# A change to a kernel

A Trainium2 kernel in raw Bass. Each change is traced through the code before it is run; then its result is given, and at the end why.

## The inputs

The reference program's inputs, by name, type and shape:

~~~text
L0_attn_x: float32 [8, 512, 128]
L0_attn_q_proj_weight: float32 [128, 128]
L0_attn_k_proj_weight: float32 [128, 128]
L0_attn_v_proj_weight: float32 [128, 128]
L0_attn_o_proj_weight: float32 [128, 128]
L0_ffn_router_w: float32 [64, 128]
L0_ffn_e_bias: float32 [64]
L0_ffn_Wg: float32 [64, 128, 64]
L0_ffn_Wu: float32 [64, 128, 64]
L0_ffn_Wd: float32 [64, 64, 128]
L0_ffn_SWg: float32 [128, 128]
L0_ffn_SWu: float32 [128, 128]
L0_ffn_SWd: float32 [128, 128]
~~~

## The kernel

This version passes the check below. Parts that the changes do not touch are left out, as marked.

~~~python
import math
from contextlib import ExitStack
import concourse.bass as bass
from concourse import mybir
F32 = mybir.dt.float32
F32R = mybir.dt.float32r
BF16 = mybir.dt.bfloat16
ALU = mybir.AluOpType
ACT = mybir.ActivationFunctionType
AX_X = mybir.AxisListType.X
P = 128
B, S, D = 8, 512, 128
NH, C = 16, 8
NT = S // P
E, I = 64, 64
PAIRS = E * I // P
SHARED = 0
# ... lines 18 to 23 stand in the diff
EPS = 1e-5
HG = 4
GROUPS = NH // HG
CHUNKS = 5
PARTS = 3
QK_ROWS = PARTS * PARTS * C
STACK = 96
VW = C + 1
VPAD = NH * VW + 32 - VW
BIG = 3.0e38
FOUND = 1.0e38
HEAD_COLS = 1280
# ... lines 36 to 79 stand in the diff
    return [(kind, n, i) for _, kind, n, i in sorted(out, key=lambda x: x[0])]
def prologue_order():
# ... lines 82 to 87 stand in the diff
LN = ("oproj", "finT")
class Segment:
    def __init__(self, tasks):
        self.tasks = tasks
        self.numbers = {}
        for kinds in (BANK_SM, BANK_O, LN, ("q", "k")) + tuple((k,) for k in {t[0] for t in tasks}):
            here = [t for t in tasks if t[0] in kinds]
            self.numbers[kinds] = {t: n + 1 for n, t in enumerate(here)}
    def nth(self, kinds, task):
        return self.numbers.get(kinds, {}).get(task, 0)
    def total(self, kinds):
        return len(self.numbers.get(kinds, {}))
def build(nc, x, xT, wqT, wkT, wvT, woT, rwT, bias, Wg, Wu, Wd, SWgu, SWd, ident, causal, out):
    x_tok = x.rearrange("(b t p) d -> b p t d", t=NT, p=P)
    out_tok = out.rearrange("(b t p) d -> b p t d", t=NT, p=P)
# ... lines 103 to 112 stand in the diff
    with ExitStack() as ctx:
        def sb(name, shape, dt=F32):
            return ctx.enter_context(nc.sbuf_tensor(name, shape, dt))
        def bank(name):
            return ctx.enter_context(nc.psum_tensor(name, [P, 512], F32))
        sems = []
        def sem(name):
            s = ctx.enter_context(nc.semaphore(name))
            sems.append(s)
            return s
        wg_hi, wg_lo = sb("wg_hi", [P, E * I], F32R), sb("wg_lo", [P, E * I], F32R)
        wu_hi, wu_lo = sb("wu_hi", [P, E * I], F32R), sb("wu_lo", [P, E * I], F32R)
        wd_sb = sb("wd_sb", [P, PAIRS * D])
        sgu_hi, sgu_lo = sb("sgu_hi", [P, 2 * P], F32R), sb("sgu_lo", [P, 2 * P], F32R)
        sd_sb = sb("sd_sb", [P, D])
        wq_sb, wk_sb, wv_sb, wo_sb = (sb(f"w{n}_sb", [P, D]) for n in "qkvo")
        rw_sb = sb("rw_sb", [P, E])
        bias_sb = sb("bias_sb", [P, E])
        id_sb = sb("id_sb", [P, P])
        id_bf = sb("id_bf", [P, P], BF16)
        causal_sb = sb("causal_sb", [P, S], BF16)
# ... lines 134 to 146 stand in the diff
        probs = sb("probs", [P, HG, HEAD_COLS])
        ev = sb("ev", [P, S])
        rden = sb("rden", [P, NT, HG])
        att = sb("att", [P, NT, D])
        y = sb("y", [P, NT, D])
        stats = sb("stats", [P, NT, 6])
        mv = sb("mv", [P, NT, 2])
        var_eps = sb("var_eps", [P, NT])
        rstd = sb("rstd", [P, NT])
        x1 = sb("x1", [P, 2, NT, D])
        x1T = sb("x1T", [P, S])
        th = sb("th", [P, NT, E])
        sfc = sb("sfc", [P, NT * E])
        pair_hi = sb("pair_hi", [P, NT * NG * 4])
        pair_lo = sb("pair_lo", [P, NT * NG * 4])
        quad_a = sb("quad_a", [P, NT * NG * 2])
        quad_b = sb("quad_b", [P, NT * NG * 2])
        gs = sb("gs", [P, NT, NG + TOPG])
        g_top = sb("g_top", [P, NT, 8])
        g_keep = sb("g_keep", [P, NT, 8])
        g_found = sb("g_found", [P, NT, NG + TOPG])
        merge_tmp = sb("merge_tmp", [P, NT * NG * 2])
        g_mask = sb("g_mask", [P, NT, NG])
        e_top = sb("e_top", [P, NT, 8])
        chosen = sb("chosen", [P, NT, E])
        w_sum = sb("w_sum", [P, NT])
# ... lines 173 to 178 left out
        acc, pg, pu, ob = bank("acc"), bank("pg"), bank("pu"), bank("ob")
        sm_bank = bank("sm0"), bank("sm1")
        st_bank = bank("st0"), bank("st1")
        x_in = sem("x_in")
        xtok_in = sem("xtok_in")
        sm_full, sm_free = sem("sm_full"), sem("sm_free")
        ob_full, ob_free = sem("ob_full"), sem("ob_free")
        part1_done = sem("part1_done")
        parts_done = sem("parts_done")
        parts_stored = sem("parts_stored")
        stacked = [sem(f"stacked{g}") for g in range(GROUPS)]
        maxparts_done = sem("maxparts_done")
# ... lines 191 to 193 left out
        var_done, rstd_done, x1_done = sem("var_done"), sem("rstd_done"), sem("x1_done")
        x1hi_done, coef_done = sem("x1hi_done"), sem("coef_done")
# ... lines 196 to 202 left out
        dve_step = sem("dve_step")
# ... lines 204 to 208 left out
        zero_done = sem("zero_done")
        const_done = sem("const_done")
# ... lines 211 to 216 left out
        for half in range(2):
# ... lines 218 to 224 left out
        def after(eng, seg, s, kinds, task, per=1):
            n = seg.nth(kinds, task)
            if n:
                eng.wait_ge(s, n * per)
        def bank_free(eng, seg, s, kinds, task, banks=1):
            n = seg.nth(kinds, task) - banks
            if n > 0:
                eng.wait_ge(s, n)
        def sm_of(seg, task):
            return sm_bank[seg.nth(BANK_SM, task) % 2]
# ... lines 235 to 248 left out
        def _(sp):
            for dst, src in ((wq_sb, wqT), (wk_sb, wkT), (wv_sb, wvT)):
                sp.dma_start(dst[:, :], src).then_inc(wqkv_in, 16)
            def load_chunk(j):
                src, _, _, place, slot = chunks[j]
                if j >= 3:
                    sp.wait_ge(stage_used, j - 1)
                sp.dma_start(place, src).then_inc(stage_in[slot], 16)
            def tasks(seg, base):
                for kind, n, i in seg.tasks:
                    task = (kind, n, i)
                    par = n % 2
                    if kind == "chunk":
                        load_chunk(i)
                        if i == 0:
                            sp.dma_start(id_sb[:, :], ident).then_inc(id_in, 16)
                            sp.dma_start(hid[:, 2, :], causal).then_inc(id_in, 16)
                    if kind == "ld":
                        after(sp, seg, sm_full, BANK_SM, ("v", n - 1, 0))
                        sp.dma_start(xT_sb[:, :], xT[base + n]).then_inc(x_in, 16)
                    if kind == "ldtok":
                        after(sp, seg, ob_free, BANK_O, ("oproj", n - 1, 0))
                        sp.dma_start(xtok_sb[:, :, :], x_tok[base + n]).then_inc(xtok_in, 16)
                    if kind == "v" and seg is PRO and n == 0:
                        for dst, src in small:
# ... lines 274 to 288 stand in the diff
                        after(sp, seg, parts_stored, ("q", "k"), ("k", n, 0), 16 * PARTS * PARTS)
                        after(sp, seg, st_full, ("st",), ("st", n - 1, 3 * (HG * i + HG) - 1))
                        hs = slice(HG * i, HG * i + HG)
                        for stack, dram in ((q_stack, q_rows_dram), (k_stack, k_rows_dram)):
                            sp.dma_start(stack[0:QK_ROWS, hs, :], dram[hs].rearrange("h a b c t -> (a b c) h t"))\
                                .then_inc(stacked[i], 16)
                    if kind == "mT":
                        after(sp, seg, sm_free, BANK_SM, (kind, n, i))
                        dst = q_stack[QK_ROWS:QK_ROWS + PARTS, HG * i:HG * i + HG, :]
                        sp.dma_start(dst.rearrange("p h (t q) -> p (h t) q", q=P), max_rows[:, :])\
                            .then_inc(maxrows_in[i], 16)
                    if kind == "coefT":
                        after(sp, seg, ob_free, BANK_O, task)
                        sp.dma_start(coef_dram[par], coef_T[:, par, :]).then_inc(coef_stored, 16)
                    if kind == "c":
                        after(sp, seg, coef_stored, ("coefT",), ("coefT", n, 0), 16)
                        before = ("h", n, 2 * i - 2) if i >= 2 else ("h", n - 1, UNITS - 3 + 2 * i)
                        after(sp, seg, h_done, ("h",), before)
                        src = coef_dram[par, 4 * i:4 * i + 4].rearrange("(e j) t -> e (j t)", e=2)
                        sp.dma_start(coef_b[:, i % 2, :, :].rearrange("p j t -> p (j t)"),
                                     src.unsqueeze(0).to_broadcast([I, 2, 2 * S])).then_inc(c_in[i % 2], 16)
                    if kind == "finx":
                        after(sp, seg, out_ready, ("finx",), (kind, n, i))
                        sp.dma_start(out_tok[base + n], out_sb[:, :, :]).then_inc(out_stored, 16)
            def finish(seg, last=False):
                if seg is PRO:
                    sp.wait_ge(w_in, 16 * (len(small) + 1))
                for s, kinds, per in ((x_in, ("ld",), 16), (xtok_in, ("ldtok",), 16),
                                      (parts_stored, ("q", "k"), 16 * PARTS * PARTS),
                                      (coef_stored, ("coefT",), 16), (out_stored, ("finx",), 16)):
                    if seg.total(kinds):
                        sp.wait_ge(s, seg.total(kinds) * per)
                for g in range(GROUPS):
                    for s, kind, per in ((stacked[g], "rs", 16 * 2), (maxrows_in[g], "mT", 16)):
                        many = sum(t[0] == kind and t[2] == g for t in seg.tasks)
                        if many:
                            sp.wait_ge(s, many * per)
                if last:
                    return
                sp.wait_ge(seg_done, 4)
                sp.sem_clear(range(sems[0].num, sems[-1].num + 1))
                sp.sem_clear(seg_done)
                sp.sem_inc(seg_go, 1)
                sp.wait_ge(seg_ack, 4)
                sp.sem_clear(seg_go)
                sp.sem_clear(seg_ack)
# ... lines 335 to 342 left out
        def _(pe):
# ... lines 344 to 347 left out
            def tasks(seg, base):
                for kind, n, i in seg.tasks:
                    task = (kind, n, i)
                    par = n % 2
# ... lines 352 to 358 left out
                    if kind == "mx" and seg is PRO and (n, i) == (0, 0):
                        pe.wait_ge(const_done, CONSTS)
                        pe.wait_ge(zero_done, 3)
                        pe.wait_ge(w_in, 16 * len(small))
                    if kind in ("q", "k"):
                        after(pe, seg, x_in, ("ld",), ("ld", n, 0), 16)
# ... lines 365 to 371 left out
                    if kind == "mx":
                        h, part = divmod(i, 3)
                        if i % (3 * HG) == 0 and seg.nth(("rs",), ("rs", n, h // HG)):
                            pe.wait_ge(stacked[h // HG], 16 * 2 * group_nth(seg, "rs", n, h // HG))
                        col = 0
                        for qb in MX_PARTS[part]:
                            wide = (qb + 1) * P
                            mm = pe.matmul(sm[:, col:col + wide], q_stack[0:QK_ROWS, h, qb * P:(qb + 1) * P],
                                           k_stack[0:QK_ROWS, h, 0:wide], start=True, stop=True)
# ... lines 381 to 387 stand in the diff
                    if kind == "st":
                        h, part = divmod(i, 3)
                        if i % (3 * HG) == 0 and seg.nth(("mT",), ("mT", n, h // HG)):
                            pe.wait_ge(maxrows_in[h // HG], 16 * group_nth(seg, "mT", n, h // HG))
                        bank_free(pe, seg, exp_done, ("st",), task, banks=2)
                        col = 0
                        for kb in ST_PARTS[part]:
                            wide = S - kb * P
                            mm = pe.matmul(st_bank[i % 2][:, col:col + wide], k_stack[:, h, kb * P:(kb + 1) * P],
                                           q_stack[:, h, kb * P:S], start=True, stop=True)
                            col += wide
                        mm.then_inc(st_full, 1)
                    if kind == "pv":
                        after(pe, seg, probs_ready, ("mask",), ("mask", n, HG * i + HG - 1))
                        after(pe, seg, sm_free, BANK_SM, ("v", n, 0))
                        for kb in range(NT):
                            wide = S - kb * P
                            for j in range(HG):
                                c0 = (HG * i + j) * VW
                                mm = pe.matmul(ob[32 * j:32 * j + 32, kb * P:S], v_sb[:, par, kb, c0:c0 + 32],
# ... lines 408 to 431 left out
                    if kind == "g":
# ... lines 433 to 435 left out
                        hi, lo = (sgu_hi[:, 0:P], sgu_lo[:, 0:P]) if i == SHARED else (wg_hi[:, w], wg_lo[:, w])
                        split_products(pg, hi, lo, par).then_inc(g_full, 1)
                    if kind == "u":
                        bank_free(pe, seg, b_done, ("u",), task)
                        w = slice((i - 1) * P, i * P)
                        hi, lo = (sgu_hi[:, P:2 * P], sgu_lo[:, P:2 * P]) if i == SHARED else (wu_hi[:, w], wu_lo[:, w])
                        split_products(pu, hi, lo, par).then_inc(u_full, 1)
                    if kind == "d":
                        if i == SHARED:
                            after(pe, seg, b_done, ("b",), ("b", n, i))
                            after(pe, seg, acc_free, ("fin",), ("fin", n - 1, 0))
# ... lines 447 to 449 left out
                        pe.matmul(acc[:, :], w, hid[:, i % 3, :], start=(i == 0), stop=(i == UNITS - 1))\
                            .then_inc(d_full, 1)
            run(pe, tasks)
        @block.scalar
        def _(act):
            def tasks(seg, base):
                for kind, n, i in seg.tasks:
                    task = (kind, n, i)
                    par = n % 2
                    if kind == "chunk":
                        _, hi, _, place, slot = chunks[i]
                        act.wait_ge(stage_in[slot], 32 if i >= 3 else 16)
# ... lines 462 to 471 stand in the diff
                        if seg is PRO and (n, i) == (0, 0):
                            act.wait_ge(stage_used, CHUNKS)
                        if part == 0 and h % HG == 0:
                            before = ("pv", n, h // HG - 1) if h else ("pv", n - 1, GROUPS - 1)
                            after(act, seg, ob_full, BANK_O, before)
                        wide = sum(S - kb * P for kb in ST_PARTS[part])
                        at = KB_AT[ST_PARTS[part][0]]
                        act.activation(probs[:, h % HG, at:at + wide], st_bank[i % 2][:, 0:wide], ACT.Exp,
                                       scale=C ** -0.5).then_inc(exp_done, 1)
                    if kind in ("pv", "attT"):
                        after(act, seg, ob_full, BANK_O, task)
                        act.activation(ev[:, :], ob[:, :], ACT.Copy).then_inc(ob_free, 1)
                    if kind == "x1T":
                        after(act, seg, ob_full, BANK_O, task)
                        act.activation(x1T[:, :], ob[:, :], ACT.Copy)
                        after(act, seg, u_full, ("u",), ("u", n - 2, UNITS - 1))
                        act.activation(x1_hi[:, par, :], ob[:, :], ACT.Copy).then_inc(x1hi_done, 1)
                    if kind == "router":
                        after(act, seg, ob_full, BANK_O, task)
                        act.activation(th[:, :, :].rearrange("p t e -> p (t e)"), ob[:, 0:NT * E], ACT.Tanh,
                                       scale=0.5).then_inc(ob_free, 1)
                    if kind == "coefT":
                        after(act, seg, ob_full, BANK_O, task)
                        after(act, seg, coef_stored, ("coefT",), ("coefT", n - 2, 0), 16)
                        act.activation(coef_T[:, par, :], ob[0:E, :], ACT.Copy).then_inc(ob_free, 1)
                    if kind == "g":
                        after(act, seg, g_full, ("g",), task)
                        before = ("d", n, i - 3) if i >= 3 else ("d", n - 1, UNITS + i - 3)
                        after(act, seg, d_full, ("d",), before)
                        act.activation(hid[:, i % 3, :], pg[:, :], ACT.Tanh, scale=0.5).then_inc(tanh_done, 1)
                    if kind == "fin":
                        after(act, seg, d_full, ("d",), ("d", n, UNITS - 1))
                        after(act, seg, ob_full, BANK_O, ("finT", n - 1, 0))
                        act.activation(ffn_T[:, :], acc[:, :], ACT.Copy).then_inc(acc_free, 1)
            run(act, tasks)
        @block.gpsimd
        def _(pool):
            pool.memset(k_stack[64:STACK, :, :], 1.0).then_inc(zero_done, 1)
            pool.wait_ge(zero_done, 1)
            pool.memset(q_stack[64:STACK, :, :], 0.0).then_inc(zero_done, 1)
            pool.wait_ge(zero_done, 2)
            pool.memset(v_sb[:, :, :, :], 0.0).then_inc(zero_done, 1)
            def tasks(seg, base):
                for kind, n, i in seg.tasks:
                    task = (kind, n, i)
                    if kind == "mask":
                        after(pool, seg, exp_done, ("st",), ("st", n, 3 * i + 2))
                        blocks = probs[:, i % HG, :].rearrange("p (a b) -> p a b", b=P)
                        for diagonal in (blocks[:, 0:5:4, :], blocks[:, 7:9, :]):
# ... lines 521 to 528 stand in the diff
                        after(pool, seg, b_done, ("b",), ("b", n, i))
                        half, j = divmod(i - 1, 2)
                        many = sum(t[0] == "c" and (t[1], t[2]) <= (n, half) and t[2] % 2 == half % 2
                                   for t in seg.tasks)
                        if many and seg.nth(("c",), ("c", n, half)):
                            pool.wait_ge(c_in[half % 2], 16 * many)
                        pool.tensor_tensor(hid[:, i % 3, :], hid[:, i % 3, :], coef_b[:, half % 2, j, :], ALU.mult)\
                            .then_inc(h_done, 1)
            run(pool, tasks)
# ... lines 538 to 626 stand in the diff
                    if kind == "chunk":
                        _, hi, lo, place, _ = chunks[i]
                        dve.wait_ge(stage_hi, i + 1)
# ... lines 630 to 641 stand in the diff
                        dst = v_sb[:, par, :, 0:NH * VW].rearrange("p t (h e) -> p t h e", e=VW)[:, :, :, 0:C]
                        dve.tensor_copy(dst, sm_of(seg, task)[:, :].rearrange("p (t h c) -> p t h c", t=NT, c=C))\
                            .then_inc(sm_free, 1)
                    if kind == "mx":
                        h, part = divmod(i, 3)
                        after(dve, seg, sm_full, BANK_SM, task)
                        col = 0
                        for qb in MX_PARTS[part]:
                            wide = (qb + 1) * P
                            last = dve.tensor_tensor_reduce(
# ... lines 652 to 669 stand in the diff
                        if seg.nth(("mT",), before):
                            dve.wait_ge(maxrows_in[before[2]], 16 * group_nth(seg, *before))
                        dve.tensor_copy(max_rows[:, :], sm_of(seg, task)[0:PARTS * HG * NT, 0:P // 2].bitcast(BF16))\
                            .then_inc(sm_free, 1)
# ... lines 674 to 686 stand in the diff
                        after(dve, seg, x1hi_done, ("x1T",), task)
                        dve.tensor_tensor(x1_lo[:, par, :], ob[:, :], x1_hi[:, par, :].bitcast(F32),
                                          ALU.subtract).then_inc(ob_free, 1)
# ... lines 690 to 696 stand in the diff
                                                 ALU.add, ALU.mult).then_inc(a_done, 1)
                    if kind == "b":
                        after(dve, seg, a_done, ("a",), ("a", n, i))
                        after(dve, seg, u_full, ("u",), ("u", n, i))
                        if i == SHARED:
                            ins = dve.scalar_tensor_tensor(hid[:, i % 3, :], hid[:, i % 3, :], 0.5, pu[:, :],
                                                           ALU.mult, ALU.mult)
                        else:
# ... lines 705 to 711 stand in the diff
            run(dve, tasks)
def kernel(**inputs):
    import numpy as np
    import concourse.bacc as bacc
    from concourse.bass_utils import run_bass_kernel_spmd
    a = {k.removeprefix("L0_attn_").removeprefix("L0_ffn_"): np.asarray(v) for k, v in inputs.items()}
    quads = {k: a[k].reshape(E // 4, 2, 2, *a[k].shape[1:]) for k in ("Wg", "Wu", "Wd")}
    arrays = {
        "x": a["x"].reshape(B * S, D),
# ... lines 721 to 723 left out
        "Wg": quads["Wg"].transpose(3, 0, 2, 4, 1).reshape(D, E * I),
        "Wu": quads["Wu"].transpose(3, 0, 2, 4, 1).reshape(D, E * I),
# ... lines 726 to 728 left out
        "causal": np.where(np.arange(S)[None, :] > np.arange(P)[:, None] + S - P, -BIG, 0.0).astype(np.float32),
# ... lines 730 to 738 left out
~~~

## The check

Each version is built for the chip and then run in the instruction-level simulator with its race detector on. The run must end, and the outputs must be finite and agree with the reference within bounds. A version can fail by a data race, a semaphore race, a deadlock, NaN or inf, wrong values, a read of memory that it has not written, or a refusal by the build. The simulator fills memory that was never written with NaN and refuses most reads of bytes that still belong to an earlier tile.

## Change 1, to the kernel above

~~~diff
--- before.py
+++ after.py
@@ -18,6 +18,7 @@
 UNITS = PAIRS + 1
 NG = 8
 GE = E // NG
+TK_STEPS = 20
 CONSTS = 4
 TOPG, TOPK = 4, 8
 ROUTE_SCALE = 2.5
@@ -36,44 +37,55 @@
 KB_AT = (0, 512, 1024, 896)
 ST_PARTS = ((0,), (1, 3), (2,))
 MX_PARTS = ((0, 1), (2,), (3,))
-def attention_places(max_at, st_at, pace, proj_at, stack_at, tail_at):
-    out = [(proj_at - 4, "ld", 0), (proj_at, "q", 0), (proj_at + 1, "k", 0), (proj_at + 2, "v", 0),
+def attention_places(max_at, st_at, pace, proj_at, stack_at, tail_at, tk_pace):
+    out = [(proj_at - 3.4, "ld", 0), (proj_at, "q", 0), (proj_at + 1, "k", 0), (proj_at + 2, "v", 0),
            (tail_at - 4, "ldtok", 0)]
+    for step in range(2):
+        out += [(proj_at + 0.5 + 0.4 * step, "qsplit", step),
+                (proj_at + 1.5 + 0.4 * step, "ksplit", step)]
     for g in range(GROUPS):
-        first, last = HG * g * pace, HG * (g + 1) * pace
+        last = HG * (g + 1) * pace
         out += [(stack_at[g] + 0.02, "rs", g),
-                (max_at + last - 0.15 * pace, "mn", g), (max_at + last + 0.15 * pace, "mT", g),
-                (st_at + last + 0.1 * pace, "pv", g), (st_at + last + 0.47 * pace, "ot", g)]
+                (max_at + last + 0.42 * pace, "mT", g),
+                (st_at + last + 0.1 * pace, "pv", g), (st_at + last + 0.42 * pace, "ot", g),
+                (st_at + last + 0.54 * pace, "on", g)]
+        for step in range(4):
+            out.append((max_at + last + (0.12 * step - 0.12) * pace, "mn", 4 * g + step))
     for h in range(NH):
         for part, off in enumerate((0.05, 0.33, 0.55)):
             out.append((max_at + (h + off) * pace, "mx", 3 * h + part))
         for part, off in enumerate((0.2, 0.45, 0.7)):
             out.append((st_at + (h + off) * pace, "st", 3 * h + part))
         out.append((st_at + (h + 0.72) * pace, "mask", h))
-    for after_tail, kind, i in ((0.1, "attT", 0), (1.1, "oproj", 0), (2.1, "x1", 0), (2.8, "x1T", 0),
-                                (3.7, "router", 0), (4.1, "tk", 0), (4.6, "tk", 1), (5.1, "tk", 2),
-                                (5.6, "tk", 3), (6.4, "coefT", 0)):
+    for after_tail, kind, i in ((0.1, "attT", 0), (1.1, "oproj", 0), (1.4, "ln", 0), (1.6, "ln", 1),
+                                (1.8, "ln", 2), (2.15, "x1", 0), (2.8, "x1T", 0), (3.7, "router", 0)):
         out.append((tail_at + after_tail, kind, i))
+    for step in range(TK_STEPS):
+        out.append((tail_at + 4.1 + tk_pace * step, "tk", step))
+    out.append((tail_at + 4.4 + tk_pace * TK_STEPS, "coefT", 0))
     return out
-STEADY = attention_places(-52, -42, 2, -58, (-55, -54, -52, -44), -8)
-PACKED = {0: attention_places(5, 12, 1, 0, (2.1, 2.2, 2.3, 2.4), 29),
-          1: attention_places(23, 31, 1, 14, (19, 23, 24.1, 28.1), 60)}
+STEADY = attention_places(-54, -43, 2, -60, (-57, -56.8, -51.9, -43.9), -10, 0.27)
+PACKED = {0: attention_places(5, 12, 1, 0, (2.1, 2.2, 2.3, 2.4), 29, 0.15),
+          1: attention_places(23, 31, 1, 14, (19, 23, 24.1, 28.1), 60, 0.15)}
+CHUNK_AT = (-3, 3, 5.5, 7.5, 9.5)
+BEYOND = 2.5
 def moe_places():
     out = []
     for u in range(UNITS):
         out += [(u, "g", u), (u + 0.25, "u", u), (u + 0.3, "a", u), (u + 0.55, "b", u),
-                (u + 1.8, "d", u)]
+                (u + 2.2, "d", u)]
         if u != SHARED:
             out.append((u + 0.6, "h", u))
     for j in range(PAIRS // 2):
         out.append((2 * j - 1.35 if j else -0.9, "c", j))
-    out += [(UNITS + 0.9, "fin", 0), (UNITS + 1.3, "finT", 0), (UNITS + 2.3, "finx", 0)]
+    out += [(UNITS + 1.25, "fin", 0), (UNITS + 1.7, "finT", 0), (UNITS + 1.8, "ln", 3),
+            (UNITS + 2.1, "ln", 4), (UNITS + 2.4, "ln", 5), (UNITS + 2.8, "finx", 0)]
     return out
 def order(first_step, last_step, batches):
     out = []
     for n in batches:
         for at, kind, i in STEADY:
-            if first_step <= math.floor(n + at / UNITS) <= last_step:
+            if first_step <= math.floor(n + (at - BEYOND) / UNITS) <= last_step:
                 out.append((n * UNITS + at, kind, n, i))
         if first_step <= n <= last_step:
             out += [(n * UNITS + at, kind, n, i) for at, kind, i in moe_places()]
@@ -82,6 +94,7 @@
     here = set(order(-2, -1, range(B)))
     out = [(at, kind, n, i) for n in PACKED for at, kind, i in PACKED[n] if (kind, n, i) in here]
     assert len(out) == len(here)
+    out += [(at, "chunk", 0, j) for j, at in enumerate(CHUNK_AT)]
     return [(kind, n, i) for _, kind, n, i in sorted(out, key=lambda x: x[0])]
 BANK_SM = ("q", "k", "v", "mx", "mT")
 BANK_O = ("pv", "ot", "attT", "oproj", "x1T", "router", "coefT", "finT")
@@ -103,10 +116,7 @@
     q_rows_dram = nc.dram_tensor("q_rows_dram", [NH, PARTS, PARTS, C, S], BF16).ap()
     k_rows_dram = nc.dram_tensor("k_rows_dram", [NH, PARTS, PARTS, C, S], BF16).ap()
     coef_dram = nc.dram_tensor("coef_dram", [2, E, S], F32).ap()
-    chunk_tasks = [("chunk", 0, j) for j in range(CHUNKS)]
-    PRO = Segment(chunk_tasks[0:1] + prologue_order())
-    at = PRO.tasks.index(("v", 0, 0)) + 1
-    PRO = Segment(PRO.tasks[:at] + chunk_tasks[1:] + PRO.tasks[at:])
+    PRO = Segment(prologue_order())
     BODY = Segment(order(0, 1, range(B)))
     EPI = Segment(order(6, 7, range(B)))
     BODY_RUNS = (B - 2) // 2
@@ -134,13 +144,13 @@
         half_power = sb("half_power", [P, NT])
         xT_sb = sb("xT_sb", [P, S])
         xtok_sb = sb("xtok_sb", [P, NT, D])
-        qk_parts = sb("qk_parts", [P, PARTS, S], BF16)
+        qk_parts = sb("qk_parts", [P, 2, PARTS, S], BF16)
         rest = sb("rest", [P, S])
         q_stack = sb("q_stack", [STACK, NH, S], BF16)
         k_stack = sb("k_stack", [STACK, NH, S], BF16)
         v_sb = sb("v_sb", [P, 2, NT, VPAD])
         max_out = sb("max_out", [P, 2, S], BF16)
-        row_max = sb("row_max", [P, HG, NT])
+        row_max = sb("row_max", [P, 2, HG, NT])
         max_rest = sb("max_rest", [P, HG * NT])
         max_parts = sb("max_parts", [P, PARTS, HG * NT], BF16)
         max_rows = sb("max_rows", [PARTS * HG * NT, P], BF16)
@@ -274,15 +284,16 @@
                             sp.dma_start(dst[:, :], src).then_inc(w_in, 16)
                     if kind == "mn" and seg is PRO and (n, i) == (0, 0):
                         sp.dma_start(wd_sb[:, :], Wd).then_inc(w_in, 16)
-                    if kind in ("q", "k"):
-                        after(sp, seg, parts_done, ("q", "k"), (kind, n, i))
+                    if kind in ("qsplit", "ksplit") and i == 1:
+                        kind = kind[0]
+                        after(sp, seg, parts_done, ("q", "k"), (kind, n, 0))
                         for g in range(GROUPS):
                             if seg.nth(("rs",), ("rs", n - 1, g)):
                                 sp.wait_ge(stacked[g], 16 * 2 * group_nth(seg, "rs", n - 1, g))
                         for p in range(PARTS):
                             for other in range(PARTS):
                                 dst = q_rows_dram[:, p, other] if kind == "q" else k_rows_dram[:, other, p]
-                                sp.dma_start(dst, qk_parts[:, p, :]).then_inc(parts_stored, 16)
+                                sp.dma_start(dst, qk_parts[:, kind == "k", p, :]).then_inc(parts_stored, 16)
                     if kind == "rs" and seg is PRO and (n, i) == (0, 0):
                         sp.wait_ge(zero_done, 3)
                     if kind == "rs":
@@ -381,7 +392,7 @@
                             col += wide
                         mm.then_inc(sm_full, 1)
                     if kind == "mT":
-                        after(pe, seg, maxparts_done, ("mn",), ("mn", n, i))
+                        after(pe, seg, maxparts_done, ("mT",), task)
                         pe.transpose(sm[0:PARTS * HG * NT, 0:P // 2].bitcast(BF16),
                                      max_parts[:, :, :].rearrange("p a b -> p (a b)"), id_bf[:, :])\
                             .then_inc(sm_full, 1)
@@ -462,10 +473,8 @@
                         act.activation(hi, place, ACT.Copy).then_inc(stage_hi, 1)
                     if kind in ("q", "k"):
                         after(act, seg, sm_full, BANK_SM, task)
-                        many = seg.nth(("q", "k"), task) - 1
-                        if many:
-                            act.wait_ge(parts_stored, 16 * PARTS * PARTS * many)
-                        act.activation(qk_parts[:, 0, :], sm_of(seg, task)[:, :], ACT.Copy).then_inc(part1_done, 1)
+                        after(act, seg, parts_stored, ("q", "k"), ("k", n - 1, 0), 16 * PARTS * PARTS)
+                        act.activation(qk_parts[:, kind == "k", 0, :], sm_of(seg, task)[:, :], ACT.Copy).then_inc(part1_done, 1)
                     if kind == "st":
                         h, part = divmod(i, 3)
                         after(act, seg, st_full, ("st",), task)
@@ -521,8 +530,8 @@
                             ins = pool.affine_select(out=diagonal, in_=diagonal, compare_op=ALU.is_ge, fill=0.0,
                                                      base=0, pattern=[[0, 2], [1, P]], channel_multiplier=-1)
                         ins.then_inc(probs_ready, 1)
-                    if kind in LN:
-                        after(pool, seg, var_done, LN, task)
+                    if kind == "ln" and i % 3 == 2:
+                        after(pool, seg, var_done, LN, ("oproj" if i == 2 else "finT", n, 0))
                         pool.tensor_tensor(rstd[:, :], var_eps[:, :], half_power[:, :], ALU.pow)\
                             .then_inc(rstd_done, 1)
                     if kind == "h":
@@ -538,89 +547,115 @@
         @block.vector
         def _(dve):
             steps = [0]
-            def done(ins):
+            last_of = {}
+            def done(ins, chain):
                 steps[0] += 1
                 ins.then_inc(dve_step, 1)
-                dve.wait_ge(dve_step, steps[0])
+                last_of[chain] = steps[0]
+            def ready(chain):
+                if chain in last_of:
+                    dve.wait_ge(dve_step, last_of[chain])
             dve.memset(half_power[:, :], -0.5).then_inc(const_done, 1)
             dve.memset(gs[:, :, NG:NG + TOPG], -BIG)
-            done(dve.memset(g_keep[:, :, TOPG:8], -BIG))
+            dve.memset(g_keep[:, :, TOPG:8], -BIG)
             dve.wait_ge(id_in, 32)
             dve.tensor_copy(id_bf[:, :], id_sb[:, :]).then_inc(const_done, 1)
             dve.tensor_copy(causal_sb[:, :], hid[:, 2, :]).then_inc(const_done, 1)
-            dve.wait_ge(zero_done, 3)
-            for par in range(2):
-                ones = v_sb[:, par, :, 0:NH * VW].rearrange("p t (h e) -> p t h e", e=VW)[:, :, :, C]
-                last = dve.memset(ones, 1.0)
-            last.then_inc(const_done, 1)
-            def norm_stats(seg, task, summed):
+            def add_residual(seg, task, x_in):
                 after(dve, seg, ob_full, BANK_O, task)
                 dve.tensor_tensor(y[:, :, :].rearrange("p t d -> p (t d)"), ob[:, :],
-                                  summed.rearrange("p t d -> p (t d)"), ALU.add).then_inc(ob_free, 1)
-                dve.wait_ge(ob_free, seg.nth(BANK_O, task))
-                for t in range(NT):
-                    last = dve.bn_stats(stats[:, t, :], y[:, t, :])
-                done(last)
-                for t in range(NT):
-                    last = dve.bn_aggr(mv[:, t, :], stats[:, t, :])
-                done(last)
-                dve.tensor_scalar(var_eps[:, :], mv[:, :, 1], EPS, None, ALU.add).then_inc(var_done, 1)
+                                  x_in.rearrange("p t d -> p (t d)"), ALU.add).then_inc(ob_free, 1)
+            def norm_step(seg, i, task):
+                if i == 0:
+                    after(dve, seg, ob_free, BANK_O, task)
+                    for t in range(NT):
+                        last = dve.bn_stats(stats[:, t, :], y[:, t, :])
+                    done(last, "ln")
+                elif i == 1:
+                    ready("ln")
+                    for t in range(NT):
+                        last = dve.bn_aggr(mv[:, t, :], stats[:, t, :])
+                    done(last, "ln")
+                else:
+                    ready("ln")
+                    dve.tensor_scalar(var_eps[:, :], mv[:, :, 1], EPS, None, ALU.add).then_inc(var_done, 1)
             def normalise(seg, task, dst, s):
                 after(dve, seg, rstd_done, LN, task)
                 for t in range(NT):
                     last = dve.tensor_scalar(dst[:, t, :], y[:, t, :], mv[:, t, 0:1], rstd[:, t:t + 1],
                                              ALU.subtract, ALU.mult)
                 last.then_inc(s, 1)
-            def group_scores():
-                done(dve.tensor_scalar(th[:, :, :], th[:, :, :], 0.5, 0.5, ALU.mult, ALU.add))
-                done(dve.tensor_tensor(sfc[:, :].rearrange("p (t e) -> p t e", t=NT), th[:, :, :],
-                                       bias_sb[:, :].unsqueeze(1).to_broadcast([P, NT, E]), ALU.add))
-                a, b = (sfc[:, :].rearrange("p (g e) -> p g e", e=2)[:, :, j] for j in range(2))
-                dve.tensor_tensor(pair_hi[:, :], a, b, ALU.max)
-                done(dve.tensor_tensor(pair_lo[:, :], a, b, ALU.min))
-            def merge(n_in, hi, lo, hi_out, lo_out, both):
-                h = [hi[:, 0:n_in].rearrange("p (g e) -> p g e", e=2)[:, :, j] for j in range(2)]
-                l = [lo[:, 0:n_in].rearrange("p (g e) -> p g e", e=2)[:, :, j] for j in range(2)]
-                m = n_in // 2
-                dve.tensor_tensor(both[:, 0:m], l[0], l[1], ALU.max)
-                dve.tensor_tensor(hi_out[:, 0:m], h[0], h[1], ALU.max)
-                done(dve.tensor_tensor(lo_out[:, 0:m], h[0], h[1], ALU.min))
-                done(dve.tensor_tensor(lo_out[:, 0:m], lo_out[:, 0:m], both[:, 0:m], ALU.max))
-            def keep_groups():
-                merge(NT * NG * 4, pair_hi, pair_lo, quad_a, quad_b, merge_tmp)
-                merge(NT * NG * 2, quad_a, quad_b, pair_hi, pair_lo, merge_tmp)
-                done(dve.tensor_tensor(gs[:, :, 0:NG], pair_hi[:, 0:NT * NG].rearrange("p (t g) -> p t g", t=NT),
-                                       pair_lo[:, 0:NT * NG].rearrange("p (t g) -> p t g", t=NT), ALU.add))
+            sfc_groups = sfc[:, :].rearrange("p (g e) -> p g e", e=GE)
+            def pairs_of(ap, many):
+                both = ap[:, 0:many].rearrange("p (g e) -> p g e", e=2)
+                return both[:, :, 0], both[:, :, 1]
+            def merge(many, hi, lo, hi_out, lo_out):
+                m = many // 2
+                dve.tensor_tensor(merge_tmp[:, 0:m], *pairs_of(lo, many), ALU.max)
+                dve.tensor_tensor(hi_out[:, 0:m], *pairs_of(hi, many), ALU.max)
+                return dve.tensor_tensor(lo_out[:, 0:m], *pairs_of(hi, many), ALU.min)
+            def merge_rest(many, lo_out):
+                m = many // 2
+                return dve.tensor_tensor(lo_out[:, 0:m], lo_out[:, 0:m], merge_tmp[:, 0:m], ALU.max)
+            def each_tile(f):
                 for t in range(NT):
-                    last = dve.max(g_top[:, t, :], gs[:, t, 0:NG])
-                done(last)
-                done(dve.tensor_copy(g_keep[:, :, 0:TOPG], g_top[:, :, 0:TOPG]))
-            def keep_experts():
-                for t in range(NT):
-                    last = dve.match_replace(g_found[:, t, :], g_keep[:, t, :], gs[:, t, :], BIG)
-                done(last)
-                done(dve.tensor_scalar(g_mask[:, :, :], g_found[:, :, 0:NG], FOUND, None, ALU.is_ge))
-                done(dve.tensor_tensor(sfc[:, :].rearrange("p (g e) -> p g e", e=GE),
-                                       sfc[:, :].rearrange("p (g e) -> p g e", e=GE),
-                                       g_mask[:, :, :].rearrange("p t g -> p (t g)").unsqueeze(2)
-                                       .to_broadcast([P, NT * NG, GE]), ALU.mult))
-                for t in range(NT):
-                    last = dve.max(e_top[:, t, :], sfc[:, t * E:(t + 1) * E])
-                done(last)
-                for t in range(NT):
-                    last = dve.match_replace(chosen[:, t, :], e_top[:, t, :], sfc[:, t * E:(t + 1) * E], BIG)
-                done(last)
-            def coefficients(seg, n):
-                done(dve.scalar_tensor_tensor(chosen[:, :, :], chosen[:, :, :], FOUND, th[:, :, :],
-                                              ALU.is_ge, ALU.mult))
-                done(dve.reduce_sum(w_sum[:, :], chosen[:, :, :], AX_X))
-                done(dve.tensor_scalar(w_sum[:, :], w_sum[:, :], 1e-20, None, ALU.add))
-                done(dve.reciprocal(w_sum[:, :], w_sum[:, :]))
-                dve.scalar_tensor_tensor(chosen[:, :, :], chosen[:, :, :], 0.5 * ROUTE_SCALE,
-                                         w_sum[:, :].unsqueeze(2).to_broadcast([P, NT, E]),
-                                         ALU.mult, ALU.mult).then_inc(coef_done, 1)
+                    last = f(t)
+                return last
+            def routing_step(i):
+                last = None
+                if i == 0:
+                    last = dve.tensor_scalar(th[:, :, :], th[:, :, :], 0.5, 0.5, ALU.mult, ALU.add)
+                elif i == 1:
+                    last = dve.tensor_tensor(sfc[:, :].rearrange("p (t e) -> p t e", t=NT), th[:, :, :],
+                                             bias_sb[:, :].unsqueeze(1).to_broadcast([P, NT, E]), ALU.add)
+                elif i == 2:
+                    dve.tensor_tensor(pair_hi[:, :], *pairs_of(sfc, NT * E), ALU.max)
+                    last = dve.tensor_tensor(pair_lo[:, :], *pairs_of(sfc, NT * E), ALU.min)
+                elif i == 3:
+                    last = merge(NT * E // 2, pair_hi, pair_lo, quad_a, quad_b)
+                elif i == 4:
+                    last = merge_rest(NT * E // 2, quad_b)
+                elif i == 5:
+                    last = merge(NT * E // 4, quad_a, quad_b, pair_hi, pair_lo)
+                elif i == 6:
+                    last = merge_rest(NT * E // 4, pair_lo)
+                elif i == 7:
+                    last = dve.tensor_tensor(gs[:, :, 0:NG], pair_hi[:, 0:NT * NG].rearrange("p (t g) -> p t g", t=NT),
+                                             pair_lo[:, 0:NT * NG].rearrange("p (t g) -> p t g", t=NT), ALU.add)
+                elif i == 8:
+                    last = each_tile(lambda t: dve.max(g_top[:, t, :], gs[:, t, 0:NG]))
+                elif i == 9:
+                    last = dve.tensor_copy(g_keep[:, :, 0:TOPG], g_top[:, :, 0:TOPG])
+                elif i == 10:
+                    last = each_tile(lambda t: dve.match_replace(g_found[:, t, :], g_keep[:, t, :], gs[:, t, :], BIG))
+                elif i == 11:
+                    last = dve.tensor_scalar(g_mask[:, :, :], g_found[:, :, 0:NG], FOUND, None, ALU.is_ge)
+                elif i == 12:
+                    last = dve.tensor_tensor(sfc_groups, sfc_groups, g_mask[:, :, :].rearrange("p t g -> p (t g)")
+                                             .unsqueeze(2).to_broadcast([P, NT * NG, GE]), ALU.mult)
+                elif i == 13:
+                    last = each_tile(lambda t: dve.max(e_top[:, t, :], sfc[:, t * E:(t + 1) * E]))
+                elif i == 14:
+                    last = each_tile(lambda t: dve.match_replace(chosen[:, t, :], e_top[:, t, :],
+                                                                 sfc[:, t * E:(t + 1) * E], BIG))
+                elif i == 15:
+                    last = dve.scalar_tensor_tensor(chosen[:, :, :], chosen[:, :, :], FOUND, th[:, :, :],
+                                                    ALU.is_ge, ALU.mult)
+                elif i == 16:
+                    last = dve.reduce_sum(w_sum[:, :], chosen[:, :, :], AX_X)
+                elif i == 17:
+                    last = dve.tensor_scalar(w_sum[:, :], w_sum[:, :], 1e-20, None, ALU.add)
+                elif i == 18:
+                    last = dve.reciprocal(w_sum[:, :], w_sum[:, :])
+                else:
+                    dve.scalar_tensor_tensor(chosen[:, :, :], chosen[:, :, :], 0.5 * ROUTE_SCALE,
+                                             w_sum[:, :].unsqueeze(2).to_broadcast([P, NT, E]),
+                                             ALU.mult, ALU.mult).then_inc(coef_done, 1)
+                    return
+                done(last, "tk")
             def tasks(seg, base):
-                steps[0] = steps[0] if seg is PRO else 0
+                steps[0] = 0
+                last_of.clear()
                 for kind, n, i in seg.tasks:
                     task = (kind, n, i)
                     par = n % 2
@@ -630,12 +665,24 @@
                         dve.tensor_tensor(lo, place, hi.bitcast(F32), ALU.subtract).then_inc(stage_used, 1)
                     if kind in ("q", "k"):
                         after(dve, seg, part1_done, ("q", "k"), task)
-                        nth = seg.nth(BANK_SM, task)
-                        dve.tensor_tensor(rest[:, :], sm_of(seg, task)[:, :], qk_parts[:, 0, :], ALU.subtract).then_inc(sm_free, 1)
-                        dve.wait_ge(sm_free, nth)
-                        done(dve.tensor_copy(qk_parts[:, 1, :], rest[:, :]))
-                        dve.tensor_tensor(qk_parts[:, 2, :], rest[:, :], qk_parts[:, 1, :], ALU.subtract)\
-                            .then_inc(parts_done, 1)
+                        bank_free(dve, seg, parts_done, ("q", "k"), task)
+                        dve.tensor_tensor(rest[:, :], sm_of(seg, task)[:, :], qk_parts[:, kind == "k", 0, :],
+                                          ALU.subtract).then_inc(sm_free, 1)
+                    if kind in ("qsplit", "ksplit"):
+                        parts = qk_parts[:, kind == "ksplit"]
+                        if i == 0:
+                            after(dve, seg, sm_free, BANK_SM, (kind[0], n, 0))
+                            done(dve.tensor_copy(parts[:, 1, :], rest[:, :]), kind)
+                        else:
+                            ready(kind)
+                            dve.tensor_tensor(parts[:, 2, :], rest[:, :], parts[:, 1, :], ALU.subtract)\
+                                .then_inc(parts_done, 1)
+                    if kind == "v" and seg is PRO and n == 0:
+                        dve.wait_ge(zero_done, 3)
+                        for half in range(2):
+                            ones = v_sb[:, half, :, 0:NH * VW].rearrange("p t (h e) -> p t h e", e=VW)[:, :, :, C]
+                            last = dve.memset(ones, 1.0)
+                        last.then_inc(const_done, 1)
                     if kind == "v":
                         after(dve, seg, sm_full, BANK_SM, task)
                         after(dve, seg, ob_full, BANK_O, ("pv", n - 2, GROUPS - 1))
@@ -652,18 +699,26 @@
                                 out=max_out[:, seg.nth(BANK_SM, task) % 2, col:col + wide],
                                 in0=sm_of(seg, task)[:, col:col + wide], in1=causal_sb[:, S - wide:S],
                                 scale=1.0, scalar=-BIG, op0=ALU.add, op1=ALU.max,
-                                accum_out=row_max[:, h % HG, qb:qb + 1])
+                                accum_out=row_max[:, h // HG % 2, h % HG, qb:qb + 1])
                             col += wide
                         last.then_inc(sm_free, 1)
                     if kind == "mn":
-                        after(dve, seg, sm_free, BANK_SM, ("mx", n, 3 * (HG * i + HG) - 1))
-                        rm = row_max[:, :, :].rearrange("p h t -> p (h t)")
-                        done(dve.tensor_scalar(max_parts[:, 0, :], rm, -1.0, None, ALU.mult))
-                        done(dve.scalar_tensor_tensor(max_rest[:, :], rm, -1.0, max_parts[:, 0, :],
-                                                      ALU.mult, ALU.subtract))
-                        done(dve.tensor_copy(max_parts[:, 1, :], max_rest[:, :]))
-                        dve.tensor_tensor(max_parts[:, 2, :], max_rest[:, :], max_parts[:, 1, :], ALU.subtract)\
-                            .then_inc(maxparts_done, 1)
+                        g, step = divmod(i, 4)
+                        rm = row_max[:, g % 2, :, :].rearrange("p h t -> p (h t)")
+                        if step == 0:
+                            after(dve, seg, sm_free, BANK_SM, ("mx", n, 3 * (HG * g + HG) - 1))
+                            done(dve.tensor_scalar(max_parts[:, 0, :], rm, -1.0, None, ALU.mult), "mn")
+                        elif step == 1:
+                            ready("mn")
+                            done(dve.scalar_tensor_tensor(max_rest[:, :], rm, -1.0, max_parts[:, 0, :],
+                                                          ALU.mult, ALU.subtract), "mn")
+                        elif step == 2:
+                            ready("mn")
+                            done(dve.tensor_copy(max_parts[:, 1, :], max_rest[:, :]), "mn")
+                        else:
+                            ready("mn")
+                            dve.tensor_tensor(max_parts[:, 2, :], max_rest[:, :], max_parts[:, 1, :],
+                                              ALU.subtract).then_inc(maxparts_done, 1)
                     if kind == "mT":
                         after(dve, seg, sm_full, BANK_SM, task)
                         before = ("mT", n, i - 1) if i else ("mT", n - 1, GROUPS - 1)
@@ -674,13 +729,18 @@
                     if kind == "ot":
                         after(dve, seg, ob_full, BANK_O, task)
                         o = ob[:, :].rearrange("p (t j e) -> p t j e", j=HG, e=32)
-                        done(dve.reciprocal(rden[:, :, :], o[:, :, :, C]))
+                        done(dve.reciprocal(rden[:, :, :], o[:, :, :, C]), "on")
+                    if kind == "on":
+                        ready("on")
+                        o = ob[:, :].rearrange("p (t j e) -> p t j e", j=HG, e=32)
                         dst = att[:, :, i * HG * C:(i + 1) * HG * C].rearrange("p t (j c) -> p t j c", c=C)
                         dve.tensor_tensor(dst, o[:, :, :, 0:C], rden[:, :, :].unsqueeze(3)
                                           .to_broadcast([P, NT, HG, C]), ALU.mult).then_inc(ob_free, 1)
                     if kind == "oproj":
                         after(dve, seg, xtok_in, ("ldtok",), ("ldtok", n, 0), 16)
-                        norm_stats(seg, task, xtok_sb[:, :, :])
+                        add_residual(seg, task, xtok_sb[:, :, :])
+                    if kind == "ln":
+                        norm_step(seg, i % 3, ("oproj" if i < 3 else "finT", n, 0))
                     if kind == "x1":
                         normalise(seg, ("oproj", n, 0), x1[:, par], x1_done)
                     if kind == "x1T":
@@ -690,7 +750,9 @@
                     if kind == "tk":
                         if i == 0:
                             after(dve, seg, ob_free, BANK_O, ("router", n, 0))
-                        (group_scores, keep_groups, keep_experts, lambda: coefficients(seg, n))[i]()
+                        else:
+                            ready("tk")
+                        routing_step(i)
                     if kind == "a":
                         after(dve, seg, tanh_done, ("g",), ("g", n, i))
                         dve.scalar_tensor_tensor(hid[:, i % 3, :], hid[:, i % 3, :], 1.0, pg[:, :],
@@ -705,7 +767,7 @@
                             ins = dve.tensor_tensor(hid[:, i % 3, :], hid[:, i % 3, :], pu[:, :], ALU.mult)
                         ins.then_inc(b_done, 1)
                     if kind == "finT":
-                        norm_stats(seg, task, x1[:, par])
+                        add_residual(seg, task, x1[:, par])
                     if kind == "finx":
                         after(dve, seg, out_stored, ("finx",), ("finx", n - 1, 0), 16)
                         normalise(seg, ("finT", n, 0), out_sb, out_ready)
~~~

### Trace

1. Hunks, in the diff's order.
- `TK_STEPS = 20` is added.
- The placement tables are rewritten: `qsplit`, `ksplit`, `on`, `ln`, four `mn` steps per group and twenty `tk` steps. STEADY moves to (-54, -43, 2, -60, ..., -10, 0.27), `d`/`fin` move later, and `BEYOND` appears.
- `chunk` tasks join the sorted prologue.
- `qk_parts` and `row_max` gain a dimension of 2.
- SP stores parts at `qsplit`/`ksplit` step 1. PE `mT` waits by its own number. ACT `q`/`k` waits on the previous batch's `k` store. Pool `pow` moves to `ln`.
- DVE `done` stops waiting, and `ready(chain)` waits instead. The DVE bodies are split up, and the ones memset moves to `v`.

2. Constants. `PAIRS = 64 * 64 // 128` = 32 and `UNITS` = 33. In BODY and EPI the sort key is `n * UNITS + at`, and every engine walks `seg.tasks` in the sorted order.

3. Query: does the q/k split keep `rest` and `qk_parts` safe? DVE order is q (0), qsplit 0 (0.5), qsplit 1 (0.9), k (1), ksplit 0 (1.5), ksplit 1 (1.9). Before overwriting `rest`, k runs `bank_free(dve, seg, parts_done, ("q", "k"), task)`. As task 2 it waits for `parts_done >= 1`, which `qsplit` 1 increments. `qsplit` 0 reads `rest` after `after(dve, seg, sm_free, BANK_SM, (kind[0], n, 0))`. ACT's next write of either half waits for both stores of n-1 (288). The Q and K halves are separate, so these accesses are ordered.

4. Row maxima. Group g writes `row_max[:, g % 2]`. `mn` steps lie at last-0.24, last, last+0.24 and last+0.48, and `mT` at last+0.84. The first `mx` of the next group (last+0.1) writes the other half. Step 0 waits on `sm_free` for the group's last `mx`, and steps 1 to 3 wait through `ready("mn")`. `maxparts_done` rises once per group, at step 3; PE waits on the number of `mT`, also one per group. Is any group cut by a segment? The cut is at `at` = -30.5. Group 2's `mn` starts at -54+24-0.24 = -30.24, so all four steps and `mT` 2 fall on one side. The counts agree.

5. `ot`/`on`: `ob_free` now comes from `on`, at +0.54*pace after `ot` at +0.42*pace. `ready("on")` orders the read of `rden`. For group 3 these are -10.16 and -9.92, before `attT` at -9.9, so DVE releases `ob` before the next bank user. This closes.

6. Initial memsets. `gs` and `g_keep` are set with no increment of their own, but later DVE work increments `const_done` and `dve_step`, and the Trainium skill calls the Vector queue strict FIFO. `tk` 10 waits on a step issued far later. `CONSTS` = 4 is met by `half_power`, `id_bf`, `causal_sb` and the ones memset at `v` (0,0), at place 2. PE needs it only at `mx` (0,0), place 5.05. The prologue does not stall there.

7. Prologue chunks at -3, 3, 5.5, 7.5, 9.5. `st` (0,0) lies at 12.2, and ACT waits `stage_used` for all 5 before writing `probs`. Chunks 3 and 4 wait on SP for `stage_used` 2 and 3, raised by DVE chunks 1 and 2, which precede them in the list. The staging places are left out.

8. Routing chain, steady. `tk` step s lies at -10+4.1+0.27*s: step 0 at -5.9, step 1 at -5.63, step 10 at -3.2, step 19 at -0.77. Each step after 0 waits through `ready("tk")`. The last increments `coef_done`. `coefT` is placed at `tail_at + 4.4 + tk_pace * TK_STEPS` = -10+4.4+5.4 = -0.2. Formerly it was -8+6.4 = -1.6.

9. Query: who needs the coefficients, and where does that task stand? `out.append((2 * j - 1.35 if j else -0.9, "c", j))` puts `c` 0 at -0.9, `c` 1 at 0.65 and `c` 15 at 28.65. So `c` 0 now comes before `coefT` of its own batch; formerly -1.6 preceded -0.9.

10. Are both in one segment? BODY is `order(0, 1, ...)`. For n=1, `coefT` gives floor(1 + (-0.2-2.5)/33) = floor(0.918) = 0, inside. MoE tasks of n=1 are in since 0 <= 1 <= 1. Keys: `c` (1,0) = 32.1, `coefT` (1,0) = 32.8. For batch 0, `coefT` is in PRO (36.4 there), so `c` (0,0) in BODY finds `nth` 0 and does not wait. Batch 2's `coefT` has floor(1.918) = 1, so it is in BODY while its `c` tasks are not. Batch 1 is therefore the pair that matters.

11. SP at `c` (1,0) runs `after(sp, seg, coef_stored, ("coefT",), ("coefT", n, 0), 16)`. `coefT` (1,0) is the first `coefT` in BODY, so the wait is `coef_stored >= 16`. The only printed increment is `sp.dma_start(coef_dram[par], coef_T[:, par, :]).then_inc(coef_stored, 16)`, in SP's own `coefT` task, key 32.8, after the wait. `coef_stored` is zero in this segment: `finish` of PRO clears the range and no earlier `coefT` is in BODY. SP waits for a DMA that it would issue itself later.

12. Can another engine free it? ACT can copy `coef_T` and raise `ob_free`, but the store is issued on SP alone. SP's `c` 0 needs the full 16, with no other source. Pool then stops at `h` (1,1) on `c_in`, and PE, ACT and DVE stop behind it. The first BODY pass never ends. EPI would repeat this with batch 7: keys 7*33-0.9 and 7*33-0.2.

13. Remaining places. `ln` 0 to 2 lie at -8.6, -8.4, -8.2 and `x1` at -7.85. `ln` 3 to 5 lie at 34.8, 35.1, 35.4 and `finx` at 35.8, that is 1.8 to 2.8 of the next batch, apart from the other `ln` use of `y`. Pool's `pow` follows DVE's `var_done` under the same LN numbering. The ends of PE, ACT, Pool and DVE segments are left out, so whether late `dve_step` increments are drained before the clear is not judged; every printed chain is consumed by a later step.

14. Weighing: the prologue shows no printed fault, and the first BODY pass meets a self-wait on SP that does not depend on timing. The forecast is a hang at `c` (1,0), with SP waiting for `coef_stored` 16.

Verdict before the run: it deadlocks (chance of passing: 3 in 100).

### Result

The version deadlocked.

~~~text
DeadlockException: Deadlock detected!
simulate(): machine quiescent with 34 timeline(s) still parked — deadlock:
  core 0 I-1823: parked on SemWait { wait: SyncWait { sync_type: semaphore, id: 135, ant_name: Some("h_done"), wait_mode: sem_ge_imm, wait_value: Some(33), wait_reg: None }, receive_overhead_ns: 29 }
  core 0 I-279: parked on SemWait { wait: SyncWait { sync_type: semaphore, id: 126, ant_name: Some("coef_stored"), wait_mode: sem_ge_imm, wait_value: Some(16), wait_reg: None }, receive_overhead_ns: 0 }
  core 0 I-3855: parked on SemWait { wait: SyncWait { sync_type: semaphore, id: 118, ant_name: Some("st_full"), wait_mode: sem_ge_imm, wait_value: Some(50), wait_reg: None }, receive_overhead_ns: 8 }
  core 0 I-4577: parked on SemWait { wait: SyncWait { sync_type: semaphore, id: 127, ant_name: Some("c_in0"), wait_mode: sem_ge_imm, wait_value: Some(144), wait_reg: None }, receive_overhead_ns: 35 }
[cut]
~~~

## Trying a fix

Steps 9 to 11 found it: `coef_stored` 16 is SP at `c` (1,0). Pool's `c_in0` 144 is that ninth even load, and `h_done` 33 is `h` (1,1). `c` 0 must sort after `coefT` at -0.2; moving it leaves the routing and bank order untouched.

~~~diff
--- before.py
+++ after.py
@@ -78,5 +78,5 @@
             out.append((u + 0.6, "h", u))
     for j in range(PAIRS // 2):
-        out.append((2 * j - 1.35 if j else -0.9, "c", j))
+        out.append((2 * j - 1.35 if j else -0.1, "c", j))
     out += [(UNITS + 1.25, "fin", 0), (UNITS + 1.7, "finT", 0), (UNITS + 1.8, "ln", 3),
             (UNITS + 2.1, "ln", 4), (UNITS + 2.4, "ln", 5), (UNITS + 2.8, "finx", 0)]
~~~

`c` (1,0) now has key 32.9, behind `coefT` (1,0) at 32.8, so SP issues the store before it waits; EPI follows the same order. `c` 0 still precedes `c` 1 at 0.65 and `h` 1 at 1.6, and its guard, `h` 30 of the batch before, lies at -2.4. No count changes. The remaining risk is a race or bound in work that the first BODY pass never reached, or in left-out lines. Chance of passing: 87 in 100.

The patched version passed the check.

The run confirms the reordering: the first body pass and the epilogue end with sound values, in the simulator only, as the patched version was not run on a chip. The patch cures the fault and adds no wait. It gives up only the earlier place of the `c` 0 load, which now follows its batch's store, as before the change. A smaller steady `tk_pace`, below 0.235, would also put `coefT` before -0.9.

## Why change 1 failed

The deciding rule comes from the code: an engine cannot pass a wait whose only increment stands later in its own stream. In the passing kernel the placement -1.6 of `coefT` before -0.9 protected `SP`. Batch 0 escapes in the body because its `coefT` is in the prologue. A chip would hang too (not run), since the Trainium skill gives each engine one instruction stream.

The trace in hindsight. The forecast of a hang was right, by the real cause. Steps 9 to 12 decided it and hold.

Step 4 has one false statement: "Step 0 waits on `sm_free` for the group's last `mx`". For steady group 2 that `mx` is at -54 + 11.55*2 = -30.9, before the cut at -30.5, while `mn` starts at -30.24. For the odd batches (batch 1 in the body, batch 7 in EPI) the cut is a segment end, so `nth` is 0, nothing is waited for, and the segment end must order it; for batch 2 both tasks are in the body and the wait is real. No fault follows.

Step 3 overstates a wait in the same way: "ACT's next write of either half waits for both stores of n-1 (288)". That holds for the second batch of a segment. For batch 2, the first `q` in the body, `k` (1,0) lies in the prologue, so `nth` is 0 and `ACT` does not wait on `parts_stored`. There `SP` waits for all of `parts_stored` in `finish` before it starts the next segment. No fault follows here either.

Steps 7 and 13 left staging places and segment ends open, being unprinted. The patched version settles only that the check accepts them.

To carry over. When placement constants that sort one engine's tasks change, recompute the keys of each producer and consumer on that same engine, per batch and segment: here `SP`'s store in `coefT` had to stay before its own wait in `c` 0.
